# A change to a kernel

A Trainium2 kernel in raw Bass. Each change is traced through the code before it is run; then its result is given, and at the end why.

## The inputs

From the reference program:

~~~python
kernel_name = 'mk_decoder_preln_d2_seqx_r8_2d64e8'
~~~

The reference program's inputs, by name, type and shape:

~~~text
x: float32 [32, 64, 128]
ctx_512: float32 [32, 64, 64]
itok_BxS2xS_0_7: int32 [32, 64, 64]
L0_attn_wq: float32 [128, 128]
L0_attn_bq: float32 [128]
L0_attn_wk: float32 [128, 128]
L0_attn_bk: float32 [128]
L0_attn_wv: float32 [128, 128]
L0_attn_bv: float32 [128]
L0_attn_wo: float32 [128, 128]
L0_attn_bo: float32 [128]
L0_xattn_Wq: float32 [128, 1024]
L0_xattn_Wk: float32 [64, 1024]
L0_xattn_Wv: float32 [64, 1024]
L0_xattn_Wo: float32 [1024, 128]
L0_xattn_bo: float32 [128]
L0_ffn_W1: float32 [128, 32]
L0_ffn_b1: float32 [32]
L0_ffn_W2: float32 [32, 8]
L0_ffn_b2: float32 [8]
L0_ffn_Wa: float32 [8, 128, 512]
L0_ffn_Wb: float32 [8, 512, 128]
L1_attn_Wq: float32 [128, 128]
L1_attn_Wk: float32 [128, 128]
L1_attn_Wv: float32 [128, 128]
L1_attn_Wo: float32 [128, 128]
L1_attn_norm_w: float32 [16]
L1_xattn_proj_in: float32 [8, 256, 128]
L1_xattn_proj_out: float32 [8, 128, 256]
L1_ffn_Wr: float32 [128, 16]
L1_ffn_br: float32 [16]
L1_ffn_W1: float32 [16, 128, 512]
L1_ffn_W3: float32 [16, 128, 512]
L1_ffn_W2: float32 [16, 512, 128]
L1_ffn_gamma: float32 [16, 128]
L1_ffn_beta: float32 [16, 128]
~~~

## The kernel

This version passes the check below. Parts that the changes do not touch are left out, as marked.

~~~python
from contextlib import ExitStack
import numpy as np
import concourse.bass as bass
from concourse import mybir
from concourse.alu_op_type import AluOpType as ALU
ACT = mybir.ActivationFunctionType
AX = mybir.AxisListType
F32 = mybir.dt.float32
I32 = mybir.dt.int32
U32 = mybir.dt.uint32
F32R = mybir.dt.float32r
B, S, D = 32, 64, 128
P = 128
T = B * S // P
EPS = 1e-5
# ... lines 16 to 20 left out
H1, D1 = 8, 16
EX, FX = 8, 256
E1, F1, K1 = 16, 512, 2
SLOTS = (K1 * B * S + E1 * (P - 1)) // P
CAP = T * P
SPARE_ROW = E1 * CAP
IDLE = K1 * B * S
CONST_WIDTHS = [P, P + H0, H1, P, P, E1, SLOTS, E1, K1 * T, 1]
G = 4
GROUPS = T // G
WHOLE = -(-((GROUPS - 1) * G * P * K1 - E1 * (P - 1)) // P)
PIECE = 2
PIECES = T // PIECE
# ... lines 34 to 43 stand in the diff
    def on(self, instruction):
        instruction.then_inc(self.sem, self.unit)
        self.n += self.unit
        return self.n
# ... lines 48 to 57 left out
def build(nc, a, out):
# ... lines 59 to 61 left out
    ctx = ExitStack()
    with ctx:
        def sem(name):
            return ctx.enter_context(nc.semaphore(name))
        def sb(name, shape, dt=F32, at=None):
            return (at or ctx).enter_context(nc.sbuf_tensor(name, shape, dt))
        def twice(name, shape, dt=F32, at=None):
            return [sb(f"{name}{u}", shape, dt, at) for u in range(2)]
# ... lines 70 to 76 stand in the diff
        consts = sb("consts", [P, a["consts"].shape[1]])
        cut = iter(np.cumsum([0] + CONST_WIDTHS).tolist())
        ident, same_head0, head_of1, causal, before, ids, slot_start, first_rows, places_of, idle_place = (
            consts[:, c:c + w] for c, w in zip(cut, CONST_WIDTHS))
        neghalf = sb("neghalf", [P, H1])
        hT = twice("hT", [P, P])
        o_tok, oT = twice("o_tok", [P, D]), twice("oT", [P, P])
        norm_sets = [tuple(twice(f"{name}_{k}_", [P, w]) for name, w in (("h", D), ("stat", 6), ("mv", 2), ("ve", 1), ("rstd", 1)))
# ... lines 85 to 87 left out
        narrow_mem = sb("narrow_mem", [P, 2 * E0 * F0])
        wza = narrow_mem[:, 0:E0 * F0].rearrange("p (e f) -> p e f", e=E0)
        wzb = narrow_mem[:, E0 * F0:].rearrange("p (e c d) -> p e c d", e=E0, d=D)
# ... lines 91 to 97 stand in the diff
        ghid = twice("ghid", [P, C0, G * P])
        wz = ExitStack()
        wza_high, wza_low = sb("wza_high", [P, E0 * F0], at=wz), sb("wza_low", [P, E0 * F0], at=wz)
        w1 = ExitStack()
        wq0, wkv0, wo0 = sb("wq0", [P, D], at=w1), sb("wkv0", [P, 2 * D], at=w1), sb("wo0", [P, D], at=w1)
        bq0, bkv0, bo0 = sb("bq0", [P, 1], at=w1), sb("bkv0", [P, 2 * D], at=w1), sb("bo0", [P, D], at=w1)
        wqk, wvo, box = sb("wqk", [P, JX, P], at=w1), sb("wvo", [P, JX, D], at=w1), sb("box", [P, D], at=w1)
        q_exps, q_pos, qf, k_exps, k_pos, kf = (twice(n, [P, P], at=w1) for n in ("q_exps", "q_pos", "qf", "k_exps", "k_pos", "kf"))
        kvb, kvsum = twice("kvb", [P, 2 * D + H0], at=w1), twice("kvsum", [P, 2, D + H0], at=w1)
        den = twice("den", [P, H0], at=w1)
        w1a = ExitStack()
        wqT, wkT, wvT = (sb(n, [P, JX, P], at=w1a) for n in ("wqT", "wkT", "wvT"))
        wox = sb("wox", [P, JX, D], at=w1a)
        w1a.close()
        w2 = ExitStack()
        qx, prT, ov = (twice(n, [P, JX, P], at=w2) for n in ("qx", "prT", "ov"))
        pr = twice("pr", [P, HX, S], at=w2)
        ctxT, ctxd = twice("ctxT", [P, 2, P], at=w2), twice("ctxd", [P, 2, P], at=w2)
        top, tot = twice("top", [P, HX], at=w2), twice("tot", [P, HX], at=w2)
# ... lines 117 to 119 left out
        rh, zl, one = sb("rh", [R0, B], at=w3), sb("zl", [B, E0], at=w3), sb("one", [B, 1], at=w3)
        best, share0 = sb("best", [B, 8], at=w3), sb("share0", [B, K0, S], at=w3)
        best_at, best_atf, zone_start = sb("best_at", [B, 8], U32, at=w3), sb("best_atf", [B, 8], at=w3), sb("zone_start", [B, 8], at=w3)
        hots0, both0 = sb("hots0", [B, K0, E0], at=w3), sb("both0", [B, E0], at=w3)
        size0_i = sb("size0_i", [B, E0], I32, at=w3)
        size0, end0, ones0 = sb("size0", [B, E0], at=w3), sb("end0", [B, E0], at=w3), sb("ones0", [B, B], at=w3)
        half_at, halves, row_start = sb("half_at", [B, K0], at=w3), sb("halves", [B, 7, E1], at=w3), sb("row_start", [B, 1], at=w3)
        in_half = sb("in_half", [B, K0, 7 * E1], at=w3)
        zslot_row, zslot_zone = sb("zslot_row", [1, ZHALVES], U32, at=w3), sb("zslot_zone", [1, ZSLOTS], U32, at=w3)
        zslot_w = sb("zslot_w", [P, ZSLOTS], at=w3)
        zx = twice("zx", [P, 2, P], at=w3)
        zhid, zhidT = twice("zhid", [P, F0], at=w3), twice("zhidT", [P, C0, P], at=w3)
        zy, YT = twice("zy", [P, D], at=w3), sb("YT", [P, B * S], at=w3)
# ... lines 133 to 135 left out
        wpi_high, wpi_low = sb("wpi_high", [P, EX, FX]), sb("wpi_low", [P, EX, FX])
        rows = twice("rows", [P, G, K1, D + 1])
# ... lines 138 to 149 left out
        hT4 = chosen[:].rearrange("p t s -> p (t s)")[:, 0:G * P].bitcast(F32).rearrange("p (t n) -> p t n", t=G)
        size, end, gap, size_i = sb("size", [1, E1]), sb("end", [1, E1]), sb("gap", [1, E1]), sb("size_i", [1, E1], I32)
        slot_ef = sb("slot_ef", [1, SLOTS])
# ... lines 153 to 162 stand in the diff
        places, answer_at = sb("places", [P, SLOTS], at=w6), twice("answer_at", [P, 1], U32, at=w6)
        aside, gb = twice("aside", [P, 1], at=w6), twice("gb", [P, 2 * D], at=w6)
        w6.close()
        silu = [t[:, 0, :] for t in ghid]
        prodT = [t[:, 1, :].rearrange("p (c n) -> p c n", n=P) for t in ghid]
# ... lines 168 to 170 left out
        a_ld, t_ld = Tally(sem("causal_weights_loaded"), 16), Tally(sem("router1_loaded"), 16)
        zones_ld, ens_ld = Tally(sem("zone_weights_loaded"), 16), Tally(sem("ensemble_weights_loaded"), 16)
# ... lines 173 to 175 left out
        filled = Tally(sem("filled"))
# ... lines 177 to 195 left out
        z_back, z_streamed = sem("z_back"), sem("z_streamed")
        gate_step = sem("gate_step")
        n1 = Norm(stream_norms, 2 * T, norm_sets[0], bank[0][:, 0:P], lambda n: norm_sets[0][0][n % 2][:], lambda n: hT[n % 2][:])
# ... lines 199 to 207 stand in the diff
        r_rooted, r_turned, r_moved = sem("r_rooted"), sem("r_turned"), sem("r_moved")
        r_step = Tally(sem("route_step"))
        rows_in, affine_in = [sem(f"rows_in{u}") for u in range(2)], [sem(f"affine_in{u}") for u in range(2)]
# ... lines 211 to 217 left out
        def run(step, n, count=T):
            if 0 <= n < count:
                step(n)
# ... lines 221 to 225 left out
        def norm_moments(z, n):
# ... lines 227 to 229 left out
            DVE.bn_stats(z.stat[n % 2][:], X[:, n, :]).then_inc(z.moments, 1)
        def norm_gather(z, n):
            DVE.wait_ge(z.moments, 3 * (z.base + n) + 1)
            if n > 1:
                DVE.wait_ge(z.normed, z.base + n - 1)
            DVE.bn_aggr(z.mv[n % 2][:], z.stat[n % 2][:]).then_inc(z.moments, 1)
        def norm_invert(z, n):
            DVE.wait_ge(z.moments, 3 * (z.base + n) + 2)
            if n > 1:
                DVE.wait_ge(z.root, z.base + n - 1)
            DVE.tensor_scalar(z.ve[n % 2][:], z.mv[n % 2][:, 1:2], EPS, None, ALU.add).then_inc(z.moments, 1)
        def norm_root(z, n):
            POOL.wait_ge(z.moments, 3 * (z.base + n + 1))
            if n > 1:
                POOL.wait_ge(z.normed, z.base + n - 1)
            POOL.tensor_tensor(z.rstd[n % 2][:], z.ve[n % 2][:], neghalf[:, 0:1], ALU.pow).then_inc(z.root, 1)
        def norm_apply(z, n):
# ... lines 247 to 250 left out
            DVE.tensor_scalar(z.h_of(n), X[:, n, :], z.mv[n % 2][:, 0:1], z.rstd[n % 2][:, 0:1],
                              ALU.subtract, ALU.mult).then_inc(z.normed, 1)
        def norm_turn(z, n):
            PE.wait_ge(z.normed, z.base + n + 1)
            if n > 0:
                PE.wait_ge(z.moved, z.base + n)
            PE.transpose(z.turn, z.h_of(n), ident).then_inc(z.turned, 1)
        def norm_move(z, n):
# ... lines 259 to 265 stand in the diff
            first_ld.on(SP.dma_start(wq0[:], a["L0_attn_wq"]))
            first_ld.on(SP.dma_start(wkv0[:, 0:D], a["L0_attn_wk"]))
# ... lines 268 to 273 left out
            first_ld.on(ACTE.dma_start(bo0[:], row(a["L0_attn_bo"])))
        def pool_first():
# ... lines 276 to 281 stand in the diff
            cx_ld.on(SP.dma_start(wqT[:], a["L0_xattn_WqT"].rearrange("(j p) n -> p j n", p=P)))
            cx_ld.on(SP.dma_start(wox[:], a["L0_xattn_Wo"].rearrange("(j p) n -> p j n", p=P)))
            cx_ld.on(SP.dma_start(box[:], row(a["L0_xattn_bo"])))
            SP.wait_ge(filled.sem, zeroed)
# ... lines 286 to 291 left out
            r_ld.on(SP.dma_start(rb1[:], a["L0_ffn_b1"].rearrange("(n o) -> n o", o=1)))
            r_ld.on(SP.dma_start(rb2[:], row(a["L0_ffn_b2"], B)))
# ... lines 294 to 300 stand in the diff
            t_ld.on(SP.dma_start(br[:], row(a["L1_ffn_br"])))
            g_ld.on(SP.dma_start(chosen[:], a["itok_tokens"].rearrange("(t p) k -> p t k", p=P)))
# ... lines 303 to 305 left out
            ens_ld.on(SP.dma_start(wpi[:], a["proj_inT"]))
            ens_ld.on(SP.dma_start(wpo[:].rearrange("p e c i -> p (e c) i"), a["proj_outT"].rearrange("e (c p) i -> p (e c) i", p=P)))
# ... lines 308 to 315 left out
        def lin_sums(n):
# ... lines 317 to 321 left out
            for b in range(2):
                rows_b = slice(b * S, b * S + S)
                PE.matmul((bank[3], bank[7])[b][:, 0:D + H0], kf[u][rows_b, :], kvb[u][rows_b, D:], start=True, stop=True).then_inc(sums_made, 1)
        def lin_apply(n):
# ... lines 326 to 330 left out
            PE.matmul(bank[4][0:S, 0:D + H0], qf[u][:, 0:S], kvsum[u][:, 0, :], start=True, stop=True)
            PE.matmul(bank[4][S:P, 0:D + H0], qf[u][:, S:P], kvsum[u][:, 1, :], start=True, stop=True).then_inc(applied, 1)
        def lin_turn(n):
# ... lines 334 to 336 left out
            PE.transpose(bank[5][:, 0:P], o_tok[n % 2][:], ident).then_inc(o_turned0, 1)
        def lin_out(n):
# ... lines 339 to 341 left out
            PE.matmul(bank[6][:, 0:P], oT[n % 2][:], wo0[:], start=True, stop=True).then_inc(projected0, 1)
        def tensor_linear():
            PE.wait_ge(filled.sem, filled.n)
# ... lines 345 to 372 left out
        def lin_mask(n):
# ... lines 374 to 377 left out
            for b in range(2):
                DVE.tensor_tensor(kvsum[u][:, b, :], (bank[3], bank[7])[b][:, 0:D + H0], same_head0, ALU.mult).then_inc(sums_masked, 1)
# ... lines 380 to 385 left out
        def lin_invert(n):
            DVE.wait_ge(divided0, 3 * n + 1)
            DVE.reciprocal(den[n % 2][:], den[n % 2][:]).then_inc(divided0, 1)
        def lin_divide(n):
            u = n % 2
            DVE.wait_ge(divided0, 3 * n + 2)
            DVE.tensor_tensor(o_tok[u][:].rearrange("p (h e) -> p h e", h=H0), bank[4][:, 0:D].rearrange("p (h e) -> p h e", h=H0),
                              den[u][:].unsqueeze(2).to_broadcast([P, H0, DH0]), ALU.mult).then_inc(divided0, 1)
        def lin_stream(n):
            DVE.wait_ge(projected0, n + 1)
            DVE.wait_ge(n0_added, n + 1)
            DVE.tensor_tensor(X[:, n, :], X[:, n, :], bank[6][:, 0:P], ALU.add).then_inc(streamed0, 1)
# ... lines 398 to 401 left out
        def vector_linear():
            DVE.wait_ge(filled.sem, filled.n)
# ... lines 404 to 421 left out
        def lin_turn_move(n):
# ... lines 423 to 425 left out
            ACTE.activation(oT[n % 2][:], bank[5][:, 0:P], ACT.Copy).then_inc(o_moved0, 1)
# ... lines 427 to 436 left out
        def scalar_linear():
            ACTE.wait_ge(filled.sem, filled.n)
# ... lines 439 to 445 left out
        def lin_add(n):
            POOL.wait_ge(n0.normed, n0.base + n + 1)
            POOL.tensor_tensor(X[:, n, :], X[:, n, :], bo0[:], ALU.add).then_inc(n0_added, 1)
        def pool_linear():
            POOL.wait_ge(filled.sem, filled.n)
# ... lines 451 to 469 left out
        def scalar_fold():
            ends(ACTE, 1)
            ACTE.wait_ge(folded, JX)
            for k in range(2):
                ACTE.activation(wvo[:, 4 * k:4 * k + 4, :], bank[2 + k][:].rearrange("p (j n) -> p j n", j=4), ACT.Copy).then_inc(fold_moved_a, 1)
# ... lines 475 to 507 left out
        def cross_mix(n):
# ... lines 509 to 511 left out
            for b in range(2):
                PE.matmul(bank[4 + b][:], ctxd[u][:, b, :], prT[u][:, :, b * S:(b + 1) * S], start=True, stop=True).then_inc(mixed, 1)
# ... lines 514 to 520 left out
        def cross_norm_turn(n):
            if n >= ZONE_LAG:
                PE.wait_ge(nz_lowered, n - ZONE_LAG + 1)
                PE.wait_ge(nz_pooled, n - ZONE_LAG + 1)
            norm_turn(nx, n)
        def zone_norm_turn(n):
            PE.wait_ge(nx.moved, nx.base + min(n + ZONE_LAG, T))
# ... lines 528 to 542 left out
        def cross_shift(n):
            u = n % 2
            for k in range(2):
# ... lines 546 to 550 left out
                DVE.tensor_reduce(top[u][:, heads], s, AX.X, ALU.max).then_inc(shifted, 1)
# ... lines 552 to 554 left out
        def cross_share(n):
            u = n % 2
            for k in range(2):
# ... lines 558 to 561 left out
                DVE.tensor_reduce(tot[u][:, heads], pr[u][:, heads, :], AX.X, ALU.add).then_inc(summed, 1)
                DVE.wait_ge(summed, 4 * n + 2 * k + 1)
                DVE.reciprocal(tot[u][:, heads], tot[u][:, heads]).then_inc(summed, 1)
        def cross_stream(n):
            DVE.wait_ge(projectedx, n + 1)
            DVE.wait_ge(nx_added, n + 1)
            DVE.tensor_tensor(X[:, n, :], X[:, n, :], bank[7][:, 0:D], ALU.add).then_inc(streamedx, 1)
# ... lines 569 to 579 left out
        def zone_lower(n):
            DVE.wait_ge(nz.moved, nz.base + n + 1)
            DVE.tensor_tensor(HT_low[:, n, :].bitcast(F32R), nz.turn, HT[:, n, :], ALU.subtract).then_inc(nz_lowered, 1)
            DVE.tensor_reduce(pooled[:, 2 * n:2 * n + 2], nz.turn.rearrange("p (b n) -> p b n", b=2), AX.X, ALU.add).then_inc(nz_pooled, 1)
        def zone_round(n):
            part = slice(n * ZONE_PART, (n + 1) * ZONE_PART)
            DVE.tensor_copy(wza_high[:, part].bitcast(F32R), narrow_mem[:, part]).then_inc(wza_rounded, 1)
# ... lines 587 to 608 left out
        def cross_raise(n):
            for k in range(2):
                heads = slice(8 * k, 8 * k + 8)
                ACTE.wait_ge(shifted, 4 * n + 2 * k + 2)
                ACTE.activation(pr[n % 2][:, heads, :], pr[n % 2][:, heads, :], ACT.Exp, scale=DX ** -0.5).then_inc(raised, 1)
        def cross_turn_move(n):
            for k in range(2):
# ... lines 616 to 618 left out
                ACTE.activation(prT[n % 2][:, 4 * k:4 * k + 4, :], bank[4 + k][:].rearrange("p (j n) -> p j n", j=4),
                                ACT.Copy).then_inc(p_moved, 1)
        def cross_mix_move(n):
            for b in range(2):
# ... lines 623 to 625 left out
                ACTE.activation(ov[n % 2][:, :, b * S:(b + 1) * S], bank[4 + b][:].rearrange("p (j n) -> p j n", j=JX),
                                ACT.Copy).then_inc(mix_moved, 1)
        def cross_query_move(n):
            for k in range(2):
# ... lines 630 to 632 left out
                ACTE.activation(qx[n % 2][:, 4 * k:4 * k + 4, :], bank[k][:].rearrange("p (j n) -> p j n", j=4),
                                ACT.Copy).then_inc(q_moved, 1)
# ... lines 635 to 644 left out
        def cross_add(n):
            POOL.wait_ge(nx.normed, nx.base + n + 1)
            POOL.tensor_tensor(X[:, n, :], X[:, n, :], box[:], ALU.add).then_inc(nx_added, 1)
        def zone_add(n):
            POOL.wait_ge(nz.normed, nz.base + n + 1)
            POOL.tensor_tensor(X[:, n, :], X[:, n, :], norm_sets[1][0][n % 2][:], ALU.add).then_inc(nz_added, 1)
        def cross_weigh(n):
            u = n % 2
            for k in range(2):
                heads = slice(8 * k, 8 * k + 8)
                POOL.wait_ge(summed, 4 * n + 2 * k + 2)
                POOL.tensor_tensor(pr[u][:, heads, :], pr[u][:, heads, :],
                                   tot[u][:, heads].unsqueeze(2).to_broadcast([P, 8, S]), ALU.mult).then_inc(shared, 1)
        def zone_remainder(n):
            part = slice(n * ZONE_PART, (n + 1) * ZONE_PART)
            POOL.wait_ge(wza_rounded, n + 1)
            POOL.tensor_tensor(wza_low[:, part].bitcast(F32R), narrow_mem[:, part], wza_high[:, part], ALU.subtract).then_inc(wza_lowered, 1)
# ... lines 662 to 689 left out
        def sync_cross():
            ends(SP, 2)
            SP.wait_ge(filled.sem, filled.n)
# ... lines 693 to 724 left out
        def zone_y_turn(n):
# ... lines 726 to 728 left out
            PE.transpose(bank[6 + n % 2][:, 0:P], zy[n % 2][:], ident).then_inc(z_y_turned, 1)
# ... lines 730 to 772 left out
        def zone_move(n):
# ... lines 774 to 776 left out
            ACTE.activation(zhidT[n % 2][:], bank[2 + n % 2][:].rearrange("p (c n) -> p c n", c=C0), ACT.Copy).then_inc(z_moved, 1)
        def zone_weigh(n):
# ... lines 779 to 781 left out
            ACTE.activation(zy[n % 2][:], bank[4 + n % 2][:, 0:D], ACT.Copy, scale=zslot_w[:, n:n + 1]).then_inc(z_weighed, 1)
        def scalar_zones():
# ... lines 784 to 786 left out
            ACTE.activation(rh[:], bank[6][0:R0, 0:B], ACT.Tanh, bias=rb1[:, 0:1], scale=1.0 / S).then_inc(z_tanh, 1)
# ... lines 788 to 797 left out
        def vector_zone_routes():
            z = z_step
            first3 = slice(0, K0)
            DVE.wait_ge(filled.sem, filled.n)
# ... lines 802 to 817 left out
            z.on(DVE.tensor_tensor(hots0[:], ids[0:B, 0:E0].unsqueeze(1).to_broadcast([B, K0, E0]),
                                   best_atf[:, first3].unsqueeze(2).to_broadcast([B, K0, E0]), ALU.is_equal))
            DVE.wait_ge(z.sem, z.n)
            z.on(DVE.tensor_reduce(both0[:], hots0[:].rearrange("b k e -> b e k"), AX.X, ALU.add))
# ... lines 822 to 824 left out
            z.on(DVE.tensor_scalar(zone_start[:], best_atf[:], float(F0), float((E0 - 1) * F0), ALU.mult, ALU.min))
# ... lines 826 to 832 left out
            z.on(DVE.tensor_tensor_scan(end0[:], ones0[:, 0:E0], size0[:], 0.0, ALU.mult, ALU.add))
# ... lines 834 to 838 left out
            z.on(DVE.tensor_tensor(hots0[:], hots0[:], end0[:].unsqueeze(1).to_broadcast([B, K0, E0]), ALU.mult))
            DVE.wait_ge(z.sem, z.n)
            z.on(DVE.tensor_reduce(half_at[:], hots0[:], AX.X, ALU.add))
            DVE.wait_ge(z_raised, 1)
            z.on(DVE.tensor_reduce(one[:], best[:, first3], AX.X, ALU.add))
            DVE.wait_ge(z.sem, z.n)
            z.on(DVE.reciprocal(one[:], one[:]))
            DVE.wait_ge(z.sem, z.n)
            z.on(DVE.tensor_tensor(in_half[:], halves[:].rearrange("b q r -> b (q r)").unsqueeze(1).to_broadcast([B, K0, 7 * E1]),
                                   half_at[:].unsqueeze(2).to_broadcast([B, K0, 7 * E1]), ALU.is_equal))
            z.on(DVE.tensor_scalar(share0[:], best[:, first3].unsqueeze(2).to_broadcast([B, K0, S]), one[:, 0:1], None, ALU.mult))
# ... lines 850 to 852 left out
            z.on(DVE.tensor_scalar(zslot_row[:], bank[4][0:1, 0:ZHALVES], float((B - 1) * S), None, ALU.min))
# ... lines 854 to 856 left out
        def zone_add_up(n, rows_at):
            DVE.wait_ge(z_y_turned, n + 1)
            for g in range(2):
                if n > 0 or g > 0:
                    DVE.wait_ge(z_added, 2 * n + g)
                there = bass.ds(rows_at[g], S)
                DVE.tensor_tensor(YT[:, there], YT[:, there], bank[6 + n % 2][:, g * S:(g + 1) * S], ALU.add).then_inc(z_added, 1)
        def gate_make(g, e, n):
            tiles = slice(g * G, (g + 1) * G)
            if n > 0:
                DVE.wait_ge(gate_step, 2 * n)
            DVE.scalar_tensor_tensor(out=picked[:], in0=chosen[:, tiles, :], scalar=float(e), in1=weight[:, tiles, :],
                                     op0=ALU.is_equal, op1=ALU.mult).then_inc(gate_step, 1)
            DVE.wait_ge(gate_step, 2 * n + 1)
            DVE.tensor_reduce(gate[:, tiles, e:e + 1], picked[:], AX.X, ALU.add).then_inc(gate_step, 1)
        def vector_zones():
# ... lines 873 to 875 left out
            DVE.wait_ge(filled.sem, filled.n)
            gates = [(g, e) for g in range(GROUPS) for e in range(E0)]
            for n in range(ZSLOTS + 3):
                if n >= 3:
                    rows_at = zone_numbers(DVE, mybir.EngineType.DVE, zslot_row, 2 * (n - 3), 2, (B - 1) * S)
# ... lines 881 to 884 left out
            for g in range(GROUPS):
                tiles = slice(g * G, (g + 1) * G)
                DVE.wait_ge(z_back, g + 1)
                DVE.tensor_tensor(X[:, tiles, :], X[:, tiles, :], bank[g][:].rearrange("p (t d) -> p t d", t=G), ALU.add).then_inc(z_streamed, 1)
            DVE.drain().then_inc(dve_end, 1)
        def zone_pick(n, rows_at):
            if n > 1:
                POOL.wait_ge(z_widened, n - 1)
            for g in range(2):
                POOL.tensor_copy(zx[n % 2][:, :, g * S:(g + 1) * S].bitcast(F32R),
                                 HT2[:, :, bass.ds(rows_at[g], S)].bitcast(F32R)).then_inc(z_picked, 1)
        def pool_zones():
# ... lines 897 to 902 stand in the diff
                rows_at = zone_numbers(POOL, mybir.EngineType.Pool, zslot_row, 2 * n, 2, (B - 1) * S)
                zone_pick(n, rows_at)
            POOL.drain().then_inc(pool_end, 1)
        def sync_zones():
            ends(SP, 3)
            SP.wait_ge(pad_made, 1)
            padded.on(SP.dma_start(a["routed_rows"].rearrange("(j p) d -> p j d", p=P),
                                   pad_row[:].unsqueeze(1).to_broadcast([P, SPARE_ROW // P + 1, D + 1])))
            ends(SP, 4)
# ... lines 912 to 918 stand in the diff
            if n > 0:
                PE.wait_ge(qkv_moved, 3 * n)
            PE.matmul(bank[1][:, 0:P], wqk1[:, 0, :], hT[u][:], start=True, stop=True)
            PE.matmul(bank[1][:, P:2 * P], wqk1[:, 1, :], hT[u][:], start=True, stop=True)
            PE.matmul(bank[1][:, 2 * P:3 * P], hT[u][:], wv1[:], start=True, stop=True).then_inc(qkv_made, 1)
        def causal_score(n):
            u = n % 2
# ... lines 926 to 951 stand in the diff
            norm_turn(n1, n)
        def ens_norm_turn(n):
            PE.wait_ge(n1.moved, n1.base + min(n + ENS_LAG, T))
            if n > 0:
                PE.wait_ge(ne_lowered, n)
            norm_turn(ne, n)
        def tensor_causal():
            ends(PE, 4)
# ... lines 960 to 1065 stand in the diff
            norm_move(n1, n)
        def causal_project_move(n):
            u = n % 2
# ... lines 1069 to 1113 stand in the diff
        counts = bank[6][:, G * E1:(2 * G + 1) * E1].rearrange("p (t e) -> p t e", t=G + 1)
        ranks, totals = counts[:, 0:G, :], counts[:, G, :]
        r_at = {}
        def flat(m):
            return m.rearrange("p t e -> p (t e)")
        def over_e(m):
            return m.unsqueeze(1).to_broadcast([P, G, E1])
        def ens_widen(g, e, n):
            for c in range(CX):
# ... lines 1123 to 1125 left out
                f, tiles = slice(c * P, (c + 1) * P), slice(g * G, (g + 1) * G)
                PE.matmul(up[:], wpi_high[:, e, f].bitcast(F32R), HT[:, tiles, :].bitcast(F32R), start=True, stop=False)
                PE.matmul(up[:], wpi_low[:, e, f].bitcast(F32R), HT[:, tiles, :].bitcast(F32R), start=False, stop=False)
                PE.matmul(up[:], wpi_high[:, e, f].bitcast(F32R), HT_low[:, tiles, :].bitcast(F32R), start=False, stop=True).then_inc(e_widened, 1)
        def ens_narrow(g, e, n):
# ... lines 1131 to 1134 left out
            for j in range(G):
                for c in range(CX):
                    m = PE.matmul(o[:, j * P:(j + 1) * P], ghid[e % 2][:, c, j * P:(j + 1) * P], wpo[:, e, c, :],
                                  start=(c == 0), stop=(c == CX - 1))
            m.then_inc(e_narrowed, 1)
        def route_turn(g):
            if g > 0:
                PE.wait_ge(r_moved, g)
            for t in range(G):
                PE.wait_ge(r_step.sem, r_at[g, "normed"] - G + 1 + t)
                m = PE.transpose(bank[7][:, t * P:(t + 1) * P], rows[g % 2][:, t, 0, 0:D], ident)
# ... lines 1146 to 1157 left out
        def tensor_ensemble():
            ends(PE, 5)
            PE.wait_ge(ens_ld.sem, ens_ld.n)
# ... lines 1161 to 1174 left out
        def ens_stream(g, e, n):
# ... lines 1176 to 1179 left out
            for j in range(G):
                t = g * G + j
                DVE.scalar_tensor_tensor(out=X[:, t, :], in0=o[:, j * P:(j + 1) * P], scalar=gate[:, t, e:e + 1], in1=X[:, t, :],
                                         op0=ALU.mult, op1=ALU.add).then_inc(e_streamed, 1)
        def route_begin(g):
# ... lines 1185 to 1188 left out
            for t in range(G):
                z.on(DVE.bn_stats(stat4[:, t, :], X[:, g * G + t, :]))
# ... lines 1191 to 1318 left out
        def route_move(g):
# ... lines 1320 to 1322 left out
            ACTE.activation(hT4, bank[7][:].rearrange("p (t n) -> p t n", t=G), ACT.Copy).then_inc(r_moved, 1)
        def route_copy(g):
# ... lines 1325 to 1327 left out
            ACTE.activation(rows[g % 2][:, :, 1, 0:D], rows[g % 2][:, :, 0, 0:D], ACT.Copy).then_inc(r_copied, 1)
        def scalar_ensemble():
            ends(ACTE, 5)
            ACTE.preload_act_table(ACT.Silu)
            for g in range(GROUPS):
                for e in range(EX):
                    n = g * EX + e
                    for c in range(CX):
# ... lines 1336 to 1338 left out
                        ACTE.activation(ghid[n % 2][:, c, :], bank[(n * CX + c) % 4][:], ACT.Relu).then_inc(e_raised, 1)
# ... lines 1340 to 1343 left out
        def route_root(g):
# ... lines 1345 to 1347 left out
            POOL.tensor_tensor(rstd4[:], ve4[:], neghalf[:, 0:G], ALU.pow).then_inc(r_rooted, 1)
# ... lines 1349 to 1370 left out
        def slot_turn(n):
# ... lines 1372 to 1377 left out
            PE.transpose(bank[2 * u][:, 0:P], xg[u][:, 0:D], ident).then_inc(x_turned, 1)
# ... lines 1379 to 1420 left out
        def slot_x_move(n):
# ... lines 1422 to 1424 left out
            ACTE.activation(hT[n % 2][:], bank[2 * (n % 2)][:, 0:P], ACT.Copy).then_inc(x_moved, 1)
# ... lines 1426 to 1432 left out
        def slot_hidden_move(n):
# ... lines 1434 to 1436 left out
            ACTE.activation(prodT[n % 2], bank[4][:].rearrange("p (c n) -> p c n", c=C1), ACT.Copy).then_inc(h_moved, 1)
# ... lines 1438 to 1446 left out
        def slot_note(n):
# ... lines 1448 to 1451 left out
            DVE.scalar_tensor_tensor(out=aside[u][:], in0=xg[u][:, D:], scalar=float(IDLE), in1=slot_start[:, n:n + 1],
                                     op0=ALU.is_ge, op1=ALU.mult).then_inc(noted, 1)
            DVE.wait_ge(noted, 2 * n + 1)
            DVE.tensor_tensor(places[:, n:n + 1], aside[u][:], xg[u][:, D:], ALU.add).then_inc(noted, 1)
        def slot_product(n):
            DVE.wait_ge(gated, n + 1)
            DVE.wait_ge(value_up, n + 1)
            DVE.tensor_tensor(silu[n % 2], silu[n % 2], bank[2 * (n % 2) + 1][:], ALU.mult).then_inc(product, 1)
        _, stat, mv, ve, rstd = norm_sets[1]
        def slot_moments(n):
# ... lines 1462 to 1470 left out
            DVE.tensor_scalar(ve[u][:], mv[u][:, 1:2], EPS, None, ALU.add).then_inc(y_moments, 1)
# ... lines 1472 to 1474 left out
            DVE.scalar_tensor_tensor(out=yn[u][:], in0=y, scalar=mv[u][:, 0:1], in1=gb[u][:, 0:D],
                                     op0=ALU.subtract, op1=ALU.mult).then_inc(y_centred, 1)
        def slot_finish(n):
# ... lines 1478 to 1480 left out
            DVE.scalar_tensor_tensor(out=yn[u][:], in0=yn[u][:], scalar=rstd[u][:, 0:1], in1=gb[u][:, D:2 * D],
                                     op0=ALU.mult, op1=ALU.add).then_inc(y_done, 1)
# ... lines 1483 to 1497 left out
        def slot_root(n):
# ... lines 1499 to 1502 left out
            POOL.tensor_tensor(rstd[u][:], ve[u][:], neghalf[:, 0:1], ALU.pow).then_inc(y_root, 1)
# ... lines 1504 to 1535 left out
        def slot_affine(n):
# ... lines 1537 to 1540 left out
            SP.dma_start(gb[u][:], a["gamma_beta"][bass.ds(e, 1), :].to_broadcast([P, 2 * D])).then_inc(affine_in[u], 16)
# ... lines 1542 to 1574 left out
        def vector_answers():
# ... lines 1576 to 1584 left out
            for i in range(PIECES):
                DVE.wait_ge(arrived[i].sem, 16)
                for k in range(K1):
                    for t in range(i * PIECE, (i + 1) * PIECE):
                        if k:
                            DVE.wait_ge(added, done - PIECE + 1)
                        DVE.scalar_tensor_tensor(out=X[:, t, :], in0=got[:, t, k, :], scalar=shares[:, k, t:t + 1], in1=X[:, t, :],
                                                 op0=ALU.mult, op1=ALU.add).then_inc(added, 1)
# ... lines 1593 to 1639 left out
~~~

## The check

Each version is built for the chip and then run in the instruction-level simulator with its race detector on. The run must end, and the outputs must be finite and agree with the reference within bounds. A version can fail by a data race, a semaphore race, a deadlock, NaN or inf, wrong values, a read of memory that it has not written, or a refusal by the build. The simulator fills memory that was never written with NaN and refuses most reads of bytes that still belong to an earlier tile.

## Change 1, to the kernel above

~~~diff
--- before.py
+++ after.py
@@ -34,10 +34,8 @@
 ZSLOTS = (K0 * B + E0) // 2
 ZHALVES = 2 * ZSLOTS
 C0, CX, C1 = F0 // P, FX // P, F1 // P
-ZONE_LAG, ENS_LAG = 5, 9
+ZONE_LAG, ENS_LAG = 5, 8
 ZONE_PART, ENS_PART = E0 * F0 // T, EX * FX // T
-W17 = H1 * (D1 + 1)
-PER_BANK = 3
 class Tally:
     def __init__(self, sem, unit=1):
         self.sem, self.unit, self.n = sem, unit, 0
@@ -70,7 +68,8 @@
         def row(src, parts=P):
             return src.rearrange("(o n) -> o n", o=1).to_broadcast([parts, src.shape[0]])
         PE, DVE, ACTE, POOL, SP = nc.tensor, nc.vector, nc.scalar, nc.gpsimd, nc.sync
-        bank = [ctx.enter_context(nc.psum_tensor(f"bank{k}", [P, 512], F32)) for k in range(8)]
+        banks = ctx.enter_context(nc.psum_tensor("banks", [P, 8, 512], F32))
+        bank = [banks[:, k, :] for k in range(8)]
         X = sb("X", [P, T, D])
         HT2 = sb("HT2", [P, 2, T * P])
         HT, HT_low = (HT2[:, k, :].rearrange("p (t n) -> p t n", t=T) for k in range(2))
@@ -91,7 +90,7 @@
         w2e = narrow_mem[:].rearrange("p (e d) -> p e d", d=D)
         wpi, wpo = sb("wpi", [P, EX, FX]), sb("wpo", [P, EX, CX, D])
         rw1, rw2, rb1, rb2 = sb("rw1", [P, R0]), sb("rw2", [R0, E0]), sb("rb1", [R0, 1]), sb("rb2", [B, E0])
-        wqk1, wv1, wo1, nw1 = sb("wqk1", [P, 2, D]), sb("wv1", [P, D]), sb("wo1", [P, D]), sb("nw1", [P, 1])
+        wqk1, wv1, wo1, nw1 = sb("wqk1", [P, 2, D]), sb("wv1", [P, D]), sb("wo1", [P, 2, D]), sb("nw1", [P, 1])
         wr, br = sb("wr", [P, E1]), sb("br", [P, E1])
         chosen, weight = sb("chosen", [P, T, S], I32), sb("weight", [P, T, CD])
         picked, gate = sb("picked", [P, G, S]), sb("gate", [P, T, EX])
@@ -153,10 +152,13 @@
         slot_e, slot_g, slot_row = (sb(n, [1, SLOTS], U32) for n in ("slot_e", "slot_g", "slot_row"))
         w4 = ExitStack()
         kT, qT = twice("kT", [P, P], at=w4), twice("qT", [P, P], at=w4)
-        by_head = [t[:].rearrange("p c n -> p (c n)").rearrange("p (k h n) -> p k h n", k=2, h=H1) for t in ghid]
-        qh, sm = [t[:, 0] for t in by_head], [t[:, 1] for t in by_head]
-        v1, o17 = twice("v1_", [P, H1, D1 + 1], at=w4), twice("o17_", [P, H1, D1 + 1], at=w4)
-        dn, sq, on = twice("dn", [P, H1], at=w4), twice("sq", [P, H1, D1], at=w4), twice("on", [P, H1, D1], at=w4)
+        v1 = [sb(f"v1_{u}", [P, H1, 2 * D1], at=w4) for u in range(3)]
+        in_hid = [t[:].rearrange("p c n -> p (c n)") for t in ghid]
+        q4, sm = [t[:, 0:4 * P].rearrange("p (s i) -> p s i", s=4) for t in in_hid], [t[:, 4 * P:8 * P].rearrange("p (h i) -> p h i", h=H1) for t in in_hid]
+        sq1, rt1 = ([t[:, k * P:(k + 2) * P].rearrange("p (b n) -> p b n", b=2) for t in in_hid] for k in (8, 10))
+        on1 = [t[:, 12 * P:14 * P].rearrange("p (r b i) -> p r b i", r=2, b=2) for t in in_hid]
+        pair_mean, causal_half = oT[0][:], o_tok[0][:, 0:S]
+        quarter_of, pairs_of, is_sum = (o_tok[0][:, S + 4 * k:S + 4 * k + 4] for k in range(3))
         w4.close()
         w6 = ExitStack()
         xg, yn = twice("xg", [P, D + 1], at=w6), twice("yn", [P, D], at=w6)
@@ -199,9 +201,10 @@
         ne = Norm(store_norms, T, norm_sets[1], bank[0][:, P:2 * P], lambda n: norm_sets[1][0][n % 2][:], lambda n: HT[:, n, :], rounds=True)
         ne_lowered = sem("ne_lowered")
         wo1_scaled = sem("wo1_scaled")
-        qkv_made, qkv_moved, spread, scored1, masked = (sem(n) for n in ("qkv_made", "qkv_moved", "spread", "scored1", "masked"))
-        mixed1, taken, divided1, rooted1, normed1 = (sem(n) for n in ("mixed1", "taken", "divided1", "rooted1", "normed1"))
-        o_turned1, o_moved1, projected1, streamed1 = (sem(n) for n in ("o_turned1", "o_moved1", "projected1", "streamed1"))
+        causal_made, qkv_made, qkv_moved, spread, scored1, masked = (sem(n) for n in (
+            "causal_made", "qkv_made", "qkv_moved", "spread", "scored1", "masked"))
+        mixed1, squared1, floored1, summed1, rooted1 = (sem(n) for n in ("mixed1", "squared1", "floored1", "summed1", "rooted1"))
+        inverted1, divided1, projected1, streamed1 = (sem(n) for n in ("inverted1", "divided1", "projected1", "streamed1"))
         wpi_rounded, wpi_lowered = sem("wpi_rounded"), sem("wpi_lowered")
         e_widened, e_raised, e_narrowed, e_streamed = (sem(n) for n in ("e_widened", "e_raised", "e_narrowed", "e_streamed"))
         rows_sent, r_scored, r_raised, r_ranked, r_copied = (sem(n) for n in ("rows_sent", "r_scored", "r_raised", "r_ranked", "r_copied"))
@@ -259,7 +262,7 @@
             ACTE.wait_ge(z.turned, z.base + n + 1)
             dst = z.hT_of(n)
             ACTE.activation(dst.bitcast(F32R) if z.rounds else dst, z.turn, ACT.Copy).then_inc(z.moved, 1)
-        zeroed = 3
+        zeroed = 4
         def sync_first():
             first_ld.on(SP.dma_start(X[:], a["x"].rearrange("b s d -> (b s) d").rearrange("(t p) d -> p t d", p=P)))
             first_ld.on(SP.dma_start(consts[:], a["consts"]))
@@ -276,6 +279,7 @@
             filled.on(POOL.memset(neghalf[:], -0.5))
             filled.on(POOL.memset(wkT[:], 0.0))
             filled.on(POOL.memset(wvT[:], 0.0))
+            filled.on(POOL.memset(wo1[:], 0.0))
             for u in range(2):
                 filled.on(POOL.memset(kvb[u][:, 2 * D:], 1.0))
         def sync_weights():
@@ -294,7 +298,9 @@
             a_ld.on(SP.dma_start(wqk1[:, 0, :], a["L1_attn_WqT"]))
             a_ld.on(SP.dma_start(wqk1[:, 1, :], a["L1_attn_WkT"]))
             a_ld.on(SP.dma_start(wv1[:], a["L1_attn_WvT"]))
-            a_ld.on(SP.dma_start(wo1[:], a["L1_attn_WoT"]))
+            for h in range(H1):
+                q, r = h // 2, h % 2
+                a_ld.on(SP.dma_start(wo1[32 * q:32 * q + D1, r, :], a["L1_attn_WoT"][h * D1:(h + 1) * D1, :]))
             for k in range(H1):
                 a_ld.on(SP.dma_start(nw1[k * D1:(k + 1) * D1, :], a["L1_attn_norm_w"].rearrange("(n o) -> n o", o=1)))
             t_ld.on(SP.dma_start(wr[:], a["L1_ffn_Wr"]))
@@ -897,6 +903,7 @@
             ends(POOL, 3)
             filled.on(POOL.memset(pad_row[:], 0.0))
             filled.on(POOL.memset(YT[:], 0.0))
+            pool_causal_tables()
         def pool_zone_slots():
             POOL.wait_ge(z_step.sem, z_at["listed"])
             for n in range(ZSLOTS):
@@ -912,7 +919,11 @@
             narrow_ld.on(SP.dma_start(w2e, a["L1_ffn_W2"].rearrange("e (c p) d -> p (e c) d", p=P)))
             for k, name in enumerate(("L1_ffn_W1", "L1_ffn_W3")):
                 experts_ld.on(SP.dma_start(w13[:, k, :].rearrange("d (e f) -> d e f", e=E1), a[name].rearrange("e d f -> d e f")))
-        head_place = [(bank[4 + hd // PER_BANK], hd % PER_BANK) for hd in range(H1)]
+        scores1 = banks[:, 2:4, 0:4 * S]
+        mixes1 = banks[:, 4:6, 0:2 * S]
+        roots1, out1 = bank[6][:, 0:4 * S], bank[7][:, 0:D]
+        def chunk(b):
+            return slice(b * S, (b + 1) * S)
         def causal_project(n):
             u = n % 2
             PE.wait_ge(n1.moved, n1.base + n + 1)
@@ -926,26 +937,35 @@
             PE.wait_ge(spread, n + 1)
             PE.wait_ge(qkv_moved, 3 * n + 3)
             if n > 0:
-                PE.wait_ge(masked, 2 * n)
-            for k in range(2):
-                PE.matmul(bank[2 + k][:], kT[u][:], qh[u][:, 4 * k:4 * k + 4, :].rearrange("p h n -> p (h n)"),
-                          start=True, stop=True).then_inc(scored1, 1)
+                PE.wait_ge(masked, n)
+            for g in range(2):
+                for b in range(2):
+                    m = PE.matmul(scores1[chunk(b), g, :], kT[u][chunk(g), chunk(b)], q4[u][chunk(g), :, chunk(b)], start=True, stop=True)
+            m.then_inc(scored1, 1)
         def causal_mix(n):
-            u = n % 2
-            PE.wait_ge(masked, 2 * n + 2)
-            if n > 0:
-                PE.wait_ge(taken, H1 * n)
-            for hd, (bk, k) in enumerate(head_place):
-                m = PE.matmul(bk[:, k * W17:(k + 1) * W17], sm[u][:, hd, :], v1[u][:].rearrange("p h d -> p (h d)"), start=True, stop=True)
+            PE.wait_ge(masked, n + 1)
+            PE.wait_ge(qkv_moved, 3 * n + 3)
+            if n > 0:
+                PE.wait_ge(divided1, n)
+            for r in range(2):
+                for q in range(4):
+                    for b in range(2):
+                        h = 2 * q + r
+                        m = PE.matmul(mixes1[32 * q:32 * q + 32, b, chunk(r)], v1[n % 3][chunk(b), h, :], sm[n % 2][chunk(b), h, :],
+                                      start=True, stop=True)
             m.then_inc(mixed1, 1)
-        def causal_turn(n):
-            PE.wait_ge(normed1, n + 1)
+        def causal_sum(n):
+            PE.wait_ge(floored1, n + 1)
+            if n > 0:
+                PE.wait_ge(rooted1, n)
+            PE.matmul(roots1, pair_mean, sq1[n % 2].rearrange("p b n -> p (b n)"), start=True, stop=True).then_inc(summed1, 1)
+        def causal_out(n):
+            PE.wait_ge(divided1, n + 1)
             if n > 0:
                 PE.wait_ge(streamed1, n)
-            PE.transpose(bank[7][:, 0:P], on[n % 2][:].rearrange("p h d -> p (h d)"), ident).then_inc(o_turned1, 1)
-        def causal_out(n):
-            PE.wait_ge(o_moved1, n + 1)
-            PE.matmul(bank[7][:, P:2 * P], oT[n % 2][:], wo1[:], start=True, stop=True).then_inc(projected1, 1)
+            for r in range(2):
+                m = PE.matmul(out1, on1[n % 2][:, r].rearrange("p b i -> p (b i)"), wo1[:, r, :], start=(r == 0), stop=(r == 1))
+            m.then_inc(projected1, 1)
         def causal_norm_turn(n):
             if n >= ENS_LAG:
                 PE.wait_ge(ne_lowered, n - ENS_LAG + 1)
@@ -960,106 +980,65 @@
             PE.wait_ge(a_ld.sem, a_ld.n)
             PE.wait_ge(filled.sem, filled.n)
             PE.wait_ge(wo1_scaled, 1)
+            PE.wait_ge(causal_made, 7)
             for m in range(T + ENS_LAG):
-                run(causal_mix, m - 4)
-                run(causal_turn, m - 7)
+                run(causal_sum, m - 5)
+                run(causal_out, m - 6)
+                run(causal_score, m - 3)
+                run(causal_project, m - 2)
                 run(causal_norm_turn, m - 1)
                 run(ens_norm_turn, m - ENS_LAG)
-                run(causal_score, m - 3)
-                run(causal_out, m - 7)
-                run(causal_project, m - 2)
+                run(causal_mix, m - 4)
             PE.drain().then_inc(pe_end, 1)
-        def causal_mask(n, k):
-            DVE.wait_ge(scored1, 2 * n + k + 1)
+        def causal_mask(n):
+            DVE.wait_ge(scored1, n + 1)
             if n > 1:
                 DVE.wait_ge(mixed1, n - 1)
-            DVE.tensor_tensor(sm[n % 2][:, 4 * k:4 * k + 4, :], bank[2 + k][:].rearrange("p (h n) -> p h n", h=4),
-                              causal.unsqueeze(1).to_broadcast([P, 4, P]), ALU.mult).then_inc(masked, 1)
-        def causal_take(n):
-            DVE.wait_ge(mixed1, n + 1)
-            if n > 1:
-                DVE.wait_ge(divided1, 7 * (n - 1))
-            for hd, (bk, k) in enumerate(head_place):
-                c = k * W17 + hd * (D1 + 1)
-                DVE.tensor_copy(o17[n % 2][:, hd, :], bk[:, c:c + D1 + 1]).then_inc(taken, 1)
-        def causal_divide(n, k):
-            u = n % 2
-            row_sum = o17[u][:, :, D1]
-            if k == 0:
-                DVE.wait_ge(taken, H1 * (n + 1))
-                if n > 1:
-                    DVE.wait_ge(normed1, n - 1)
-                m = DVE.scalar_tensor_tensor(out=dn[u][:], in0=row_sum, scalar=-1.0, in1=row_sum, op0=ALU.mult, op1=ALU.max)
-            else:
-                DVE.wait_ge(divided1, 7 * n + k)
-            if k == 1:
-                m = DVE.tensor_scalar(dn[u][:], dn[u][:], 1.0, None, ALU.max)
-            if k == 2:
-                m = DVE.reciprocal(dn[u][:], dn[u][:])
-            if k == 3:
-                if n > 1:
-                    DVE.wait_ge(o_turned1, n - 1)
-                m = DVE.tensor_tensor(on[u][:], o17[u][:, :, 0:D1], dn[u][:].unsqueeze(2).to_broadcast([P, H1, D1]), ALU.mult)
-            if k == 4:
-                m = DVE.tensor_tensor(sq[u][:], on[u][:], on[u][:], ALU.mult)
-            if k == 5:
-                m = DVE.tensor_reduce(dn[u][:], sq[u][:], AX.X, ALU.add)
-            if k == 6:
-                m = DVE.tensor_scalar(dn[u][:], dn[u][:], 1.0 / D1, EPS, ALU.mult, ALU.add)
-            m.then_inc(divided1, 1)
-        def causal_scale(n):
-            u = n % 2
+            DVE.tensor_tensor(sm[n % 2].rearrange("p (g s) i -> p g s i", g=2), scores1.rearrange("p g (s i) -> p g s i", s=4),
+                              causal_half.unsqueeze(1).unsqueeze(1).to_broadcast([P, 2, 4, S]), ALU.mult).then_inc(masked, 1)
+        def causal_floor(n):
+            DVE.wait_ge(squared1, n + 1)
+            DVE.tensor_scalar(sq1[n % 2], sq1[n % 2], is_sum[:, 0:1], None, ALU.max).then_inc(floored1, 1)
+        def causal_invert(n):
             DVE.wait_ge(rooted1, n + 1)
-            DVE.tensor_tensor(on[u][:], on[u][:], dn[u][:].unsqueeze(2).to_broadcast([P, H1, D1]), ALU.mult).then_inc(normed1, 1)
+            DVE.reciprocal(rt1[n % 2], rt1[n % 2]).then_inc(inverted1, 1)
+        def causal_divide(n):
+            DVE.wait_ge(inverted1, n + 1)
+            if n > 1:
+                DVE.wait_ge(projected1, n - 1)
+            DVE.tensor_tensor(on1[n % 2].rearrange("p r b i -> p b r i"), mixes1.rearrange("p b (r i) -> p b r i", r=2),
+                              rt1[n % 2].rearrange("p b (r i) -> p b r i", r=2), ALU.mult).then_inc(divided1, 1)
         def causal_stream(n):
             DVE.wait_ge(projected1, n + 1)
-            DVE.tensor_tensor(X[:, n, :], X[:, n, :], bank[7][:, P:2 * P], ALU.add).then_inc(streamed1, 1)
+            DVE.tensor_tensor(X[:, n, :], X[:, n, :], out1, ALU.add).then_inc(streamed1, 1)
         def ens_norm_moments(n):
             DVE.wait_ge(streamed1, n + 1)
             norm_moments(ne, n)
         def ens_lower(n):
             DVE.wait_ge(ne.moved, ne.base + n + 1)
             DVE.tensor_tensor(HT_low[:, n, :].bitcast(F32R), ne.turn, HT[:, n, :], ALU.subtract).then_inc(ne_lowered, 1)
-        wpi_f, wpi_hf, wpi_lf = (w[:].rearrange("p e f -> p (e f)") for w in (wpi, wpi_high, wpi_low))
-        def ens_round(n):
-            part = slice(n * ENS_PART, (n + 1) * ENS_PART)
-            DVE.tensor_copy(wpi_hf[:, part].bitcast(F32R), wpi_f[:, part]).then_inc(wpi_rounded, 1)
         def vector_causal():
             ends(DVE, 4)
             DVE.wait_ge(a_ld.sem, a_ld.n)
             DVE.tensor_scalar(wo1[:], wo1[:], nw1[:, 0:1], None, ALU.mult).then_inc(wo1_scaled, 1)
             DVE.wait_ge(filled.sem, filled.n)
-            DVE.wait_ge(wo1_scaled, 1)
-            DVE.wait_ge(ens_ld.sem, ens_ld.n)
+            DVE.wait_ge(causal_made, 7)
             for m in range(T + ENS_LAG):
-                run(causal_scale, m - 7)
                 run(lambda n: norm_apply(n1, n), m - 1)
                 run(lambda n: norm_apply(ne, n), m - ENS_LAG)
                 run(lambda n: norm_moments(n1, n), m)
-                run(ens_norm_moments, m - 8)
-                run(lambda n: causal_divide(n, 0), m - 5)
+                run(ens_norm_moments, m - 7)
                 run(lambda n: norm_gather(n1, n), m)
-                run(lambda n: norm_gather(ne, n), m - 8)
-                run(lambda n: causal_divide(n, 1), m - 5)
+                run(causal_invert, m - 5)
                 run(lambda n: norm_invert(n1, n), m)
-                run(lambda n: causal_divide(n, 2), m - 5)
-                run(lambda n: norm_invert(ne, n), m - 8)
-                run(lambda n: causal_divide(n, 3), m - 5)
-                run(causal_take, m - 4)
-                run(lambda n: causal_divide(n, 4), m - 5)
-                run(lambda n: causal_mask(n, 0), m - 3)
-                run(lambda n: causal_divide(n, 5), m - 5)
-                run(lambda n: causal_mask(n, 1), m - 3)
-                run(lambda n: causal_divide(n, 6), m - 5)
-                run(causal_stream, m - 7)
-                run(ens_round, m)
+                run(causal_divide, m - 5)
+                run(lambda n: norm_gather(ne, n), m - 7)
+                run(lambda n: norm_invert(ne, n), m - 7)
+                run(causal_stream, m - 6)
+                run(causal_mask, m - 3)
                 run(ens_lower, m - ENS_LAG)
+                run(causal_floor, m - 4)
             DVE.drain().then_inc(dve_end, 1)
-        def causal_turn_move(n):
-            ACTE.wait_ge(o_turned1, n + 1)
-            if n > 1:
-                ACTE.wait_ge(projected1, n - 1)
-            ACTE.activation(oT[n % 2][:], bank[7][:, 0:P], ACT.Copy).then_inc(o_moved1, 1)
         def causal_norm_move(n):
             if n > 1:
                 ACTE.wait_ge(qkv_made, n - 1)
@@ -1069,45 +1048,73 @@
             ACTE.wait_ge(qkv_made, n + 1)
             if n > 1:
                 ACTE.wait_ge(spread, n - 1)
-                ACTE.wait_ge(scored1, 2 * n - 2)
-                ACTE.wait_ge(mixed1, n - 1)
+                ACTE.wait_ge(scored1, n - 1)
             ACTE.activation(qT[u][:], bank[1][:, 0:P], ACT.Copy).then_inc(qkv_moved, 1)
             ACTE.activation(kT[u][:], bank[1][:, P:2 * P], ACT.Copy).then_inc(qkv_moved, 1)
-            ACTE.activation(v1[u][:, :, 0:D1], bank[1][:, 2 * P:3 * P].rearrange("p (h d) -> p h d", h=H1), ACT.Copy).then_inc(qkv_moved, 1)
+            if n > 2:
+                ACTE.wait_ge(mixed1, n - 2)
+            ACTE.activation(v1[n % 3][:, :, 0:D1], bank[1][:, 2 * P:3 * P].rearrange("p (h d) -> p h d", h=H1), ACT.Copy).then_inc(qkv_moved, 1)
+        def causal_square(n):
+            ACTE.wait_ge(mixed1, n + 1)
+            if n > 1:
+                ACTE.wait_ge(summed1, n - 1)
+            ACTE.activation(sq1[n % 2], mixes1, ACT.Square).then_inc(squared1, 1)
+        def causal_root(n):
+            ACTE.wait_ge(summed1, n + 1)
+            if n > 1:
+                ACTE.wait_ge(divided1, n - 1)
+            ACTE.activation(rt1[n % 2].rearrange("p b n -> p (b n)"), roots1, ACT.Sqrt, scale=EPS).then_inc(rooted1, 1)
+        wpi_f, wpi_hf, wpi_lf = (w[:].rearrange("p e f -> p (e f)") for w in (wpi, wpi_high, wpi_low))
+        def ens_round(n):
+            part = slice(n * ENS_PART, (n + 1) * ENS_PART)
+            ACTE.activation(wpi_hf[:, part].bitcast(F32R), wpi_f[:, part], ACT.Copy).then_inc(wpi_rounded, 1)
         def scalar_causal():
             ends(ACTE, 4)
+            ACTE.preload_act_table(ACT.Sqrt)
+            ACTE.wait_ge(ens_ld.sem, ens_ld.n)
             ACTE.wait_ge(a_ld.sem, a_ld.n)
             ACTE.wait_ge(filled.sem, filled.n)
             for m in range(T + ENS_LAG):
-                run(causal_turn_move, m - 7)
+                run(causal_root, m - 5)
+                run(causal_project_move, m - 2)
                 run(causal_norm_move, m - 1)
                 run(lambda n: norm_move(ne, n), m - ENS_LAG)
-                run(causal_project_move, m - 2)
+                run(ens_round, m)
+                run(causal_square, m - 4)
             ACTE.drain().then_inc(act_end, 1)
         def causal_spread(n):
             u = n % 2
             POOL.wait_ge(qkv_moved, 3 * n + 1)
             if n > 1:
-                POOL.wait_ge(scored1, 2 * n - 2)
-            POOL.tensor_tensor(qh[u], qT[u][:].unsqueeze(1).to_broadcast([P, H1, P]),
-                               head_of1.unsqueeze(2).to_broadcast([P, H1, P]), ALU.mult).then_inc(spread, 1)
-        def causal_root(n):
-            POOL.wait_ge(divided1, 7 * (n + 1))
-            POOL.tensor_tensor(dn[n % 2][:], dn[n % 2][:], neghalf[:, 0:H1], ALU.pow).then_inc(rooted1, 1)
+                POOL.wait_ge(scored1, n - 1)
+            POOL.tensor_tensor(q4[u], qT[u][:].unsqueeze(1).to_broadcast([P, 4, P]),
+                               quarter_of.unsqueeze(2).to_broadcast([P, 4, P]), ALU.mult).then_inc(spread, 1)
         def ens_remainder(n):
             part = slice(n * ENS_PART, (n + 1) * ENS_PART)
             POOL.wait_ge(wpi_rounded, n + 1)
             POOL.tensor_tensor(wpi_lf[:, part].bitcast(F32R), wpi_f[:, part], wpi_hf[:, part], ALU.subtract).then_inc(wpi_lowered, 1)
+        def pool_causal_tables():
+            h = head_of1.rearrange("p (q r) -> p r q", r=2)
+            POOL.tensor_tensor(causal_half, causal[:, 0:S], causal[:, S:P], ALU.add).then_inc(causal_made, 1)
+            POOL.tensor_tensor(quarter_of, head_of1[:, 0:4], head_of1[:, 4:8], ALU.add).then_inc(causal_made, 1)
+            POOL.tensor_tensor(pairs_of, h[:, 0, :], h[:, 1, :], ALU.add).then_inc(causal_made, 1)
+            POOL.tensor_tensor(is_sum[:, 1:3], h[:, 1, 0:2], h[:, 1, 2:4], ALU.add).then_inc(causal_made, 1)
+            POOL.wait_ge(causal_made, 4)
+            POOL.tensor_tensor(is_sum[:, 0:1], is_sum[:, 1:2], is_sum[:, 2:3], ALU.add).then_inc(causal_made, 1)
+            POOL.wait_ge(causal_made, 5)
+            POOL.tensor_scalar(is_sum[:, 3:4], is_sum[:, 0:1], 1.0 / D1 - 1.0 / D1 / EPS, 1.0 / D1 / EPS, ALU.mult, ALU.add).then_inc(causal_made, 1)
+            POOL.wait_ge(causal_made, 6)
+            POOL.tensor_tensor(pair_mean.rearrange("p (q k) -> p q k", q=4), pairs_of.unsqueeze(2).to_broadcast([P, 4, 32]),
+                               is_sum[:, 3:4].unsqueeze(1).to_broadcast([P, 4, 32]), ALU.mult).then_inc(causal_made, 1)
         def pool_causal():
             ends(POOL, 4)
-            for u in range(2):
-                filled.on(POOL.memset(v1[u][:], 1.0))
+            for v in v1:
+                filled.on(POOL.memset(v[:], 1.0))
             POOL.wait_ge(ens_ld.sem, ens_ld.n)
             for m in range(T + ENS_LAG):
                 run(lambda n: norm_root(n1, n), m)
-                run(lambda n: norm_root(ne, n), m - 8)
                 run(causal_spread, m - 2)
-                run(causal_root, m - 5)
+                run(lambda n: norm_root(ne, n), m - 7)
                 run(ens_remainder, m)
             POOL.drain().then_inc(pool_end, 1)
         logits = bank[6][:, 0:G * E1].rearrange("p (t e) -> p t e", t=G)
~~~

### Trace

1. The hunks, in order.
 - Constants: ENS_LAG goes from 9 to 8; W17 and PER_BANK are removed.
 - PSUM: eight tensors become one `banks` [P,8,512], with `bank[k]` as views.
 - wo1 becomes [P,2,D].
 - w4: v1 becomes three [P,8,32] buffers. q4, sm, sq1, rt1 and on1 are cut from ghid. Tables are placed in oT[0] and o_tok[0].
 - Semaphores: causal_made, squared1, floored1, summed1 and inverted1 are new; taken, normed1, o_turned1 and o_moved1 are gone.
 - zeroed is 4, with a new memset of wo1; eight DMAs now load wo1.
 - pool_zones calls pool_causal_tables.
 - Causal score, mix, sum, out, mask, floor, invert and divide are rewritten on banks 2-7. ens_round moves to ACT, and root becomes a Sqrt.

2. wo1 fill. pool_first increments filled in the order neghalf, wkT, wvT, wo1, so `SP.wait_ge(filled.sem, zeroed)` at 4 covers exactly the wo1 memset. That wait stands before the a_ld DMAs in sync_weights. The DMAs write partitions 32q..32q+15 at r = h%2; the rest stays 0. DVE waits for the full a_ld count. nw1[32q+d] holds norm_w[d], because nw1 repeats every 16 partitions, so the scaling is right. PE waits for wo1_scaled.

3. Sizes. T = 16. The old by_head used k=2, h=8, n=128 over the whole of ghid, so ghid has 2048 elements. New slices: q4 0-511, sm 512-1023, sq1 1024-1279, rt1 1280-1535, on1 1536-1791. They are disjoint and inside. w4 drops from 512+544+528 to 512+768 floats, and wo1 grows by 512 bytes. o_tok[0] uses 64+12 of 128 columns.

4. Tables. Is each one written before it is read? Four independent Pool ops bring causal_made to 4, and waits at 4, 5 and 6 guard the dependent ones; the total is 7, the value PE and DVE wait for. Pool itself reads quarter_of (increment 2) only after its waits at 4 to 6. The old users of oT and o_tok are in the linear phase, and `ends(POOL, 3)` stands before the tables. The printed zone code does not name them. is_sum[:,0] is 1 on odd 16-partition groups. pair_mean is 1/16 there and 1/(16·EPS) on even groups, inside each 32-partition quarter.

5. Scores. `scores1[chunk(b), g, :]` takes kT rows 64g..64g+63 (heads 4g..4g+3), and quarter_of keeps head 4g+s. M=64, N=256. Two row tiles are in flight; do they share a bank? The Trainium skill's PSUM page warns that different row tiles may not write one bank at once. Here g picks both the row tile and bank 2+g, while b picks different partitions. That closes it. The causal matrix is block diagonal, so the sum of its halves gives each partition its own block.

6. Mix. `mixes1[32*q:32*q+32, b, chunk(r)]` has row tile 64b and bank 4+b, so row tiles again use separate banks; q picks quadrants 0 to 3. Output rows 32q..+15 are head 2q+r, and rows 32q+16..+31 are row sums, since v1 columns 16-31 stay 1.0 from the memset. r=1 with start=True clears written bits but not data, and nothing accumulates across r. A tile of 64 rows by 32 columns starts at 0/64 and 0/32/64/96, within the 32-aligned rule.

7. Arithmetic. After the floor, the even rows hold o² (max with 0) and the sum rows max(s²,1). The sum matmul gives Σo²/(16·EPS) + max(s²,1). Sqrt with scale=EPS gives sqrt(mean o² + EPS·d²), where d = max(|s|,1). So o times the reciprocal equals the old (o/d)/sqrt(mean (o/d)²+EPS). The sum rows of on1 are finite, bounded by about 316, and meet zero rows of wo1. wo1[32q+d, r] is head 2q+r, matching on1[:, r]. The value is unchanged.

8. Buffers, at n=5.
 - mask waits mixed1≥4, so mix 3 has left sm[1].
 - The v1[2] write waits mixed1≥3, so mix 2, the previous user of slot 2, is done.
 - spread waits scored1≥4, so score 3 has read q4[1]; project_move waits both spread≥4 and scored1≥4 for qT and kT.
 - square waits summed1≥4, root waits divided1≥4, divide waits projected1≥4. Each releases the n-2 use.
 
 For n<2 nothing is owed. v1 with n<3 needs only the memsets, through ACT's filled wait. The order in which the engine functions are emitted, which fixes that `filled.n`, is left out.

9. Banks across engines.
 - Banks 4 and 5: ACT squares tile n, then floor, sum, root, invert and DVE divide follow in one chain, and mix n+1 waits `divided1, n`+1 in its own numbering (divided1≥5 for tile 5). ACT and DVE never overlap.
 - Bank 6: sum waits rooted1≥n. Bank 7: out waits streamed1≥n. Banks 2 and 3: masked≥n. Bank 1: qkv_moved≥3n.
 - Bank 0 with lag 8: at m=12, n1 turn 11 waits ne_lowered≥4, which is ens 0..3, all turned so far. ens turn 4 waits n1.moved≥12, which is tile 11 just turned. No PE, ACT or DVE overlap remains. At m=23, min(23,16)=16 is reachable.

10. Deadlock? Take m=12.
 - PE: sum 7 needs floor 7 (DVE m=11). Out 6 needs divide 6 (m=11). Score 9 needs spread 9 and mask 8 (m=11). Project 10 needs n1 move 10 (m=11). Turn 11 needs DVE apply 11, first in m=12. ens turn 4 needs ACT move 11, which stands behind root 7 and project_move 10, both fed by earlier PE work. Mix 8 needs divided1≥8, so divide 7, fed by root 7 and invert 7.
 - DVE before divide 7 needs neither mix 8 nor square 8. Mask 9 needs mix 7 (m=11). Floor 8 is last and needs square 8, ACT's last, after mix 8.
 - Pool: spread 10 needs project_move 10; ne root 5 needs DVE invert 5; remainder 12 needs ACT round 12.
 
 There is no cycle. First trips skip the missing stages, and the tail only drops them. Each consumer waits for a count its producer reaches: 16 per stage and 48 for qkv_moved.

11. ens moments at m-7 need stream m-7, issued at m-1, so ens moment 5 at m=12 finds stream 5 from m=11. Apply is at m-8, after Pool root at m-7. The ne double-buffer waits keep their form.

12. ens_round on ACT: ACT waits ens_ld, Pool waits wpi_rounded, and DVE no longer touches wpi. Copy into an F32R view already occurs in norm_move. Parts 0..15 of 128 cover 2048.

13. Operands. mask and divide have one PSUM input each and at most three free dims. DVE reads across two banks, with a step of 512 inside the partition. Pool touches only SBUF. ACT's Sqrt input is at least 1. A PSUM tensor of 16 KiB fills the partition exactly; the Trainium skill does not say whether a builder limits it. Hidden uses of `bank[k]` as a view, or of W17, cannot be seen.

14. Weighing: no fault is found. The riskiest new access is the tiled mix into banks 4 and 5, closed against its readers by `PE.wait_ge(divided1, n)` and against row-tile collision by b choosing the bank. What remains is builder legality of the 64x32 tiles and of the single PSUM tensor. The forecast is a pass.

Verdict before the run: it passes the check (chance of passing: 80 in 100).

### Result

The version passed the check. It also gave the right result on a Trainium2 chip.

## Why change 1 passed

A near version deadlocked:

~~~text
DeadlockException: Deadlock detected!
simulate(): machine quiescent with 9 timeline(s) still parked — deadlock:
  Core 0: ACT waits for PE, PE waits for ACT.
  Core 0: ACT is stuck at I-11027 (Activation, kernel.py:264): store_norm_turned (Sem128) is 16 and must be >= 17. PE I-9745 (Matmult, kernel.py:260) would add 1, but comes 1 instruction after I-9744, where PE is stuck; 15 more instructions would add to it.
  Core 0: PE is stuck at I-9744 (EventSemaphore, just before kernel.py:260): stream_norm_moved (Sem124) is 39 and must be >= 40. ACT I-11030 (Activation, kernel.py:264) would add 1, but comes 2 instructions after I-11027, where ACT is stuck; 8 more instructions would add to it.
[cut]
~~~

From that version to this one:

~~~diff
--- before.py
+++ after.py
@@ -987,6 +987,6 @@
                 run(causal_score, m - 3)
                 run(causal_project, m - 2)
+                run(causal_norm_turn, m - 1)
                 run(ens_norm_turn, m - ENS_LAG)
-                run(causal_norm_turn, m - 1)
                 run(causal_mix, m - 4)
             PE.drain().then_inc(pe_end, 1)
@@ -1078,6 +1078,6 @@
                 run(causal_root, m - 5)
                 run(causal_project_move, m - 2)
+                run(causal_norm_move, m - 1)
                 run(lambda n: norm_move(ne, n), m - ENS_LAG)
-                run(causal_norm_move, m - 1)
                 run(ens_round, m)
                 run(causal_square, m - 4)
~~~

The place where this version could most easily break is bank 0. It holds both norm turns, and `PE.wait_ge(n1.moved, n1.base + min(n + ENS_LAG, T))` gates each ens turn. With ENS_LAG 8, ens turn n is issued at m = n+8 and, up to m = 16, needs stream tile m-1 moved. That tile is turned and moved in the same trip.

`run(causal_norm_turn, m - 1)` stands before `run(ens_norm_turn, m - ENS_LAG)` on PE. On ACT, `run(causal_norm_move, m - 1)` stands before the ne move. Both therefore come first.

The near version had both pairs reversed, and it stopped at m=8. PE waits for `stream_norm_moved` to be at least 40, which is base 32 + 8, so tile 7 must be moved; the value is 39. ACT I-11030, which would add 1, sits behind I-11027. That instruction waits for `store_norm_turned` of at least 17 (base 16 + 1), to be added by PE I-9745 behind PE's own wait. The turn of tile 7 was also queued later on PE.

By the code, either reversal alone closes a cycle (not run).

The rule comes from the code and the message: a queue parked on a wait never reaches the later instruction that would satisfy it. The race detector stayed silent, and the chip's result was right.

The trace in hindsight. Step 10 decides it: at m=12 it puts turn 11 ahead of ens turn 4, whose ACT move 11 "stands behind root 7 and project_move 10", both fed by earlier PE work. Step 9 gives the matching counts, ne_lowered≥4 and n1.moved≥12 above the base. Neither step names the same-trip order as the thin point, and step 14 ranks the tiled mix as riskiest instead.

Points that rested on left-out parts include the block-diagonal causal matrix (step 5), the emission order behind `filled.n` (step 8), and hidden uses of `bank[k]` or W17 (step 13). The result settles these, along with the legality of the 64x32 tiles and of the single PSUM tensor.

To carry over. When a lag between two interleaved stages is shortened, or their calls are reordered, work out for each cross-stage wait which trip produces its last increment. If it is the same trip, the producer must come before the waiter on every queue involved.
